# A change to a kernel

A Trainium2 kernel in raw Bass. Each change is traced through the code before it is run; then its result is given, and at the end why.

## The inputs

From the reference program:

~~~python
kernel_name = 'mk_gnn_resnorm_d4_gnn_r16_0a25a1'
~~~

The reference program's inputs, by name, type and shape:

~~~text
x: float32 [3125, 256]
src: int32 [53125]
dst: int32 [53125]
edge_type_3: int32 [53125]
edge_type_8: int32 [53125]
edge_weight: float32 [53125]
node_type_4: int32 [3125]
L0_gnn_W: float32 [256, 256]
L0_gnn_M: float32 [256, 256]
L1_gnn_W0: float32 [256, 256]
L1_gnn_al0: float32 [4, 64]
L1_gnn_ar0: float32 [4, 64]
L1_gnn_b0: float32 [256]
L1_gnn_W1: float32 [256, 256]
L1_gnn_al1: float32 [4, 64]
L1_gnn_ar1: float32 [4, 64]
L1_gnn_b1: float32 [256]
L2_gnn_W_Q: float32 [3, 4, 8, 32, 32]
L2_gnn_W_K: float32 [3, 4, 8, 32, 32]
L2_gnn_W_V: float32 [3, 4, 8, 32, 32]
L2_gnn_W_E: float32 [3, 3, 8, 32, 32]
L2_gnn_mu: float32 [3, 8, 3]
L2_gnn_Wo: float32 [3, 256, 256]
L2_gnn_bo: float32 [3, 256]
L2_gnn_ln1_g: float32 [3, 256]
L2_gnn_ln1_b: float32 [3, 256]
L2_gnn_ln2_g: float32 [3, 256]
L2_gnn_ln2_b: float32 [3, 256]
L2_gnn_w1: float32 [3, 256, 1024]
L2_gnn_b1: float32 [3, 1024]
L2_gnn_w2: float32 [3, 1024, 256]
L2_gnn_b2: float32 [3, 256]
L2_gnn_out_g: float32 [256]
L2_gnn_out_b: float32 [256]
L3_gnn_weight: float32 [8, 8192]
~~~

## The kernel

This version passes the check below. Parts that the changes do not touch are left out, as marked.

~~~python
from collections import namedtuple
from contextlib import ExitStack, contextmanager
import numpy as np
import concourse.bass as bass
from concourse import mybir
F32 = mybir.dt.float32
BF16 = mybir.dt.bfloat16
I32 = mybir.dt.int32
ALU = mybir.AluOpType
ACT = mybir.ActivationFunctionType
AX = mybir.AxisListType
P = 128
N = 3125
D = 256
# ... lines 15 to 18 left out
HD = 8
# ... lines 20 to 57 left out
    def wait(self, at=None):
# ... lines 59 to 74 left out
def build(nc, io):
# ... lines 76 to 97 left out
    ident = keep("ident", [P, P])
# ... lines 99 to 101 left out
    X = keep("X", [P, T + 1, D])
# ... lines 103 to 112 left out
                    def sb(self, name, shape, dt=F32):
                        return st.enter_context(nc.sbuf_tensor(nc.make_name(name, True), shape, dt))
# ... lines 115 to 131 left out
    with stage() as s:
        s_c, s_z, s_i = s.sem("c"), s.sem("z"), s.sem("i")
        io_i = s.sb("io_i", [P, P], I32)
        io_p = s.sb("io_p", [P, 1], I32)
        with nc.Block() as blk:
            @blk.gpsimd
            def _(e):
                nc.gpsimd.iota(io_i[:, :], pattern=[[1, P]], base=0, channel_multiplier=0).then_inc(s_i, 1)
                nc.gpsimd.iota(io_p[:, :], pattern=[[0, 1]], base=0, channel_multiplier=1).then_inc(s_i, 1)
                nc.gpsimd.memset(ident[:, :], 0.0).then_inc(s_z, 1)
                e.wait_ge(s_z, 1)
                nc.gpsimd.affine_select(out=ident[:, :], in_=ident[:, :], compare_op=ALU.not_equal, fill=1.0,
                                        base=0, pattern=[[-1, P]], channel_multiplier=1).then_inc(s_c, 1)
            @blk.vector
            def _(e):
                nc.vector.memset(eps_c[:, :], EPS)
                nc.vector.memset(X[:, T - 1:, :], 0.0)
# ... lines 149 to 152 left out
                nc.vector.tensor_copy(ident_b[:, :], ident[:, :])
    with ExitStack() as sorting:
# ... lines 155 to 159 left out
        with stage() as s:
# ... lines 161 to 168 left out
            with nc.Block() as blk:
                @blk.scalar
                def _(e):
# ... lines 172 to 180 left out
                    e.dma_start(X[:, 0:T - 1, :], io["x"][0:(T - 1) * P, :].rearrange("(t p) d -> p t d", p=P)
                                ).then_inc(s_d, 16)
                    e.dma_start(X[0:TAIL, T - 1, :], io["x"][(T - 1) * P:N, :]).then_inc(s_d, 16)
# ... lines 184 to 237 left out
                def _(e):
                    e.wait_ge(s_r, 1)
                    for f in range(7):
                        for g in range(RG):
                            last = nc.tensor.transpose(ptr[f][:, g * RP:(g + 1) * RP],
                                                       rows[:, f, g * EP:(g + 1) * EP], ident[0:RP, 0:RP])
                        last.then_inc(s_t, 1)
        pref = skeep("pref", [P, T, EJ + 1])
        with stage() as s:
# ... lines 247 to 249 left out
            with nc.Block() as blk:
# ... lines 251 to 271 left out
                def _(e):
                    e.sem_inc(s_e, 2)
                    def step(u, par, i):
                        e.wait_ge(s_m, u + 3)
                        nc.scalar.copy(pref[:, :, bass.ds(u * SORT_J + 1, SORT_J)],
                                       pc[par][:, 0:SORT_J * T].rearrange("p (j t) -> p t j", t=T)).then_inc(s_e, 1)
                    steps(e, NSORT, step)
        with stage() as s:
# ... lines 280 to 321 left out
            pt = [s.ps(f"pt{k}", [P, 8, P], BF16) for k in range(2)]
            pl = s.ps("pl", [EP, 512])
            px = s.ps("px", [P, 512])
            py = s.ps("py", [P, 512])
# ... lines 326 to 334 left out
            with nc.Block() as blk:
# ... lines 336 to 367 left out
                def _(e):
# ... lines 369 to 379 left out
                    def turn(u):
# ... lines 381 to 383 left out
                        for k in range(SORT_J):
                            last = nc.tensor.transpose(pt[k // 8][:, k % 8, 0:EP], oh[:, k, :], ident_b[0:EP, 0:EP])
                        last.then_inc(s_t, 1)
                    def rows(u):
                        if u:
                            e.wait_ge(s_xe, u)
                        for h in range(2):
                            last = nc.tensor.transpose(px[:, h * P:(h + 1) * P], X[:, u, h * P:(h + 1) * P], ident[:, :])
                        last.then_inc(s_xt, 1)
                    def tables_of(u):
# ... lines 394 to 399 left out
                        if u == 2:
                            e.wait_ge(s_ts, 1)
                            e.wait_ge(s_tr, 1)
                            nc.tensor.transpose(pty[:, 0:T], ty_r[:, :], ident[0:T, 0:T]).then_inc(s_tt, 1)
# ... lines 404 to 429 left out
                def _(e):
                    def rows(t):
                        e.wait_ge(s_pw, t + 1)
                        nc.scalar.copy(H[:, t, :] if t < T else beyond_h[:, :], pw[:, 0:D]).then_inc(s_ew, 1)
# ... lines 434 to 436 left out
                        nc.scalar.copy(ys[:, t % 2, :], py[:, 0:D]).then_inc(s_ey, 1)
# ... lines 438 to 446 left out
                    def turned(u):
# ... lines 448 to 450 left out
                        for k in range(2):
                            last = nc.scalar.copy(oht[:, u % 2, 8 * k:8 * k + 8, 0:EP], pt[k][:, :, 0:EP])
                        last.then_inc(s_a, 1)
                    def columns(u):
                        e.wait_ge(s_xt, u + 1)
                        nc.scalar.copy(xT[:, u % 2, :], px[:, 0:D]).then_inc(s_xe, 1)
# ... lines 457 to 471 left out
                def _(e):
# ... lines 473 to 475 left out
                    nc.vector.tensor_reduce(tot[:, :], pref[:, :, 1:EJ + 1], AX.X, ALU.add).then_inc(s_tp, 1)
# ... lines 477 to 491 left out
                    for u in range(NSORT):
# ... lines 493 to 495 left out
                        if u == 0:
                            e.wait_ge(s_up, 4)
                            B.do(nc.vector.tensor_tensor(own[:, 0, :], send[0:T, 1:T + 1], ident[0:T, 0:T], ALU.mult))
                            B.do(nc.vector.tensor_copy(qp_f[:, :], q_i[:, 0:PAIRS]))
                            B.step(nc.vector.tensor_copy(q_f[:, :], q_i[:, :]))
                            B.step(nc.vector.tensor_reduce(ends[:, 0:1], own[:, 0, :], AX.X, ALU.add))
                            nc.vector.tensor_scalar(q_f[:, :], q_f[:, :], ends[:, 0:1], None, ALU.is_ge).then_inc(s_qt, 1)
                        if u == 2:
# ... lines 504 to 510 left out
                            B.step(nc.vector.tensor_tensor(own[:, 1, :], pend[0:T, :], ident[0:T, 0:T], ALU.mult))
                            B.step(nc.vector.tensor_reduce(ends[:, 1:2], own[:, 1, :], AX.X, ALU.add))
# ... lines 513 to 548 left out
                        L.step(nc.vector.tensor_reduce(spos[:, :], sel[:, :, :], AX.X, ALU.add))
# ... lines 550 to 597 left out
    ORDER_V_DOTS = order("s0 W0 P6 s1 R0 W1 P7 s2 t D1 s3 A0 R1 W2 D2 s4 A1 W3 D3 A2 s5 R2 A3 s6 A4 s7 R3 A5")
    ORDER_V_SUMS = order("W0 P12 P13 W1 P14 P15 W2 t D1 A0 A1 D2 A2 W3 A3 D3 A4 A5 B A6 A7 A8 A9 A10 A11 L")
    ORDER_T_DOTS = order("l G0 C1 h3 G1 h4 G2 h5 h6 G3 h7 G4 C3 C4 G5 C5 n0 G6 n1 G7 n2")
    ORDER_T_SUMS = order("l G0 C1 G1 Q0 Q1 G2 Q2 Q3 G3 G4 C3 G5 C4 C5 G6 G7")
    def attend(Qs, heads, row, at_k, idx, table, scratch, lay, plus=None):
# ... lines 603 to 616 left out
        with stage() as s:
# ... lines 618 to 634 left out
            tail = scratch[:, scratch.shape[1] - 3 * P:]
            FR, S1 = tail[:, 0:2 * P], tail[:, 2 * P:3 * P]
# ... lines 637 to 661 left out
            with nc.Block() as blk:
# ... lines 663 to 672 left out
                def _(e):
                    for w in range(nw):
                        for q in range(quads(w)):
                            if dots and w >= RW - 1:
                                e.wait_ge(s_pp, (w + 3 - RW) * NU + QU * (q + 1))
                            elif w >= RW:
# ... lines 679 to 689 left out
                def _(e):
# ... lines 691 to 719 left out
                    def T1(w):
# ... lines 721 to 723 left out
                        nc.tensor.transpose(sc_t, scw[:, w % 2, :, :].rearrange("p h c -> p (h c)"), ident[:, :]).then_inc(s_T1, 1)
# ... lines 725 to 728 left out
                    def T5(w):
                        e.wait_ge(s_eg, w + 1)
                        last = nc.tensor.transpose(ex_t, S1, ident[:, :])
# ... lines 732 to 740 left out
                    def agg(w, n):
# ... lines 742 to 747 left out
                        elif n % QU == 0:
# ... lines 749 to 758 left out
                    for r in range(nw + 2):
                        for kind, p in order_t:
                            if kind == "l" and r + 1 < nw:
                                tn = tiles(r + 1)
                            elif kind == "Q" and 0 < r < nw and p < quads(r):
                                qrows(r, tl, p)
                            elif kind == "h" and 0 < r < nw:
                                qhalf(r, tl, p)
                            elif kind == "n" and r + 1 < nw:
                                qhalf(r + 1, tn, p)
                            elif kind == "G" and r >= 2:
# ... lines 770 to 772 left out
                            elif kind == "C" and 0 < r <= nw:
# ... lines 774 to 776 left out
                def _(e):
# ... lines 778 to 793 left out
                    def own_share(w):
                        e.wait_ge(s_ex, w + 1)
                        for c in (WC - 2, WC - 1):
                            for h in range(HD):
                                v = one(w, c, h * HW, (h + 1) * HW)
                                last = nc.scalar.activation(v, v, ACT.Copy, scale=one(w, c, D + h, D + h + 1))
                        last.then_inc(s_mp, 1)
                    def weights(w):
# ... lines 802 to 806 left out
                        if dots:
                            e.wait_ge(s_T5, w + 1)
                            nc.scalar.copy(span(w, 0, NEAR, D, W8), ex[:, 0:NEAR, :])
                            nc.scalar.copy(span(w, NEAR, WC, D, W8), ex[:, NEAR:WC, :]).then_inc(s_ex, 1)
                        else:
                            e.wait_ge(s_fac, w + 1)
                            nc.scalar.copy(span(w, 0, WC, D, W8), ex).then_inc(s_ex, 1)
                            nc.scalar.copy(facs[:, w % 2, :], fac).then_inc(s_fc, 1)
                    def factors(w):
                        e.wait_ge(s_fac, w + 1)
                        nc.scalar.copy(facs[:, w % 2, :], fac).then_inc(s_fc, 1)
# ... lines 818 to 835 left out
                def _(e):
# ... lines 837 to 854 left out
                    def red(w, q):
                        e.wait_ge(s_mul, 3 + w * NP + 2 * q + 2)
                        nc.vector.tensor_reduce(scw[:, w % 2, :, 4 * q:4 * q + 4].rearrange("p h c -> p c h"),
                                                prod[:, q % 2, :, :].rearrange("p c (h x) -> p c h x", h=HD),
                                                AX.X, ALU.add).then_inc(s_red, 1)
                    def leaky(w):
# ... lines 861 to 864 left out
                        nc.vector.tensor_reduce(sc, pq[0][:, 0:3 * P].rearrange("p (c r h) -> p h c r", r=3, h=HD), AX.X, ALU.add
# ... lines 866 to 934 left out
                    for r in range(nw + 2):
                        b = r - 2
                        for kind, p in order_v:
                            if kind == "s" and r < nw:
                                dot(r, p)
                            elif kind == "R" and r < nw:
                                red(r, p)
                            elif kind == "L" and r < nw:
                                leaky(r)
                            elif kind == "B" and r < T:
                                residual(r)
                            elif kind == "D" and 0 < r <= nw:
                                (D1, D2, D3)[p - 1](r - 1)
                            elif kind == "W" and b >= 0 and p < quads(b):
                                weigh(b, 4 * p, 4 * p + (2 if dots and p == NQ - 1 else 4)).then_inc(s_m, 1)
                            elif kind == "P" and b >= 1:
                                add(b - 1, tl, p)
                            elif kind == "t" and b >= 0:
                                tl = tiles(b)
                                rescale(b, tl)
                            elif kind == "A" and b >= 0 and p < count(b):
# ... lines 956 to 962 left out
    def sum_edges(idx, table, lo_s, tile_, w_s=None, sort=None):
        with stage() as s:
# ... lines 965 to 1003 left out
            with nc.Block() as blk:
# ... lines 1005 to 1054 left out
                def _(e):
                    if sort:
                        e.wait_ge(s_in, 32)
                        for k, f in enumerate((F_SRC, F_LO, F_DST, F_I8, F_W)):
                            for g, n in enumerate(LNS):
                                last = nc.tensor.transpose(pp[k][:, g * P:g * P + n], field(rt, g, n, f), ident[0:n, 0:n])
# ... lines 1061 to 1068 left out
                        for k, f in enumerate((F_I3, F_LO, F_DST)):
                            if k:
                                e.wait_ge(s_pv, k)
                            for g, n in enumerate(LN):
                                last = nc.tensor.transpose(pp[(k + 7) % 8][:, g * P:g * P + n], field(rtp, g, n, f), ident[0:n, 0:n])
# ... lines 1074 to 1101 left out
                def _(e):
                    if sort:
                        nc.scalar.copy(acc[:, :, 0:D], H[:, :, :]).then_inc(s_h, 1)
                        e.wait_ge(s_in, 32)
                        col = rt[:, :, :].rearrange("p g (e f) -> p g e f", f=REC)[:, :, :, F_LO]
                        nc.scalar.copy(lo_b[:, 0:LG - 1, :], col[:, 0:LG - 1, :])
                        nc.scalar.copy(lo_b[0:LNS[-1], LG - 1, :], col[0:LNS[-1], LG - 1, :]).then_inc(s_lo, 1)
                        e.wait_ge(s_ip, 64)
                        col = rtp.rearrange("p g (e f) -> p g e f", f=REC)[:, :, :, F_LO]
                        nc.scalar.copy(lo_bp[:, 0:LG - 1, :], col[:, 0:LG - 1, :])
                        nc.scalar.copy(lo_bp[0:LN[-1], LG - 1, :], col[0:LN[-1], LG - 1, :]).then_inc(s_lop, 1)
# ... lines 1113 to 1116 left out
                        nc.scalar.copy(dsth, bc(dstp[:, :].rearrange("p (w c) -> p w c", c=WC), 2, HD)).then_inc(s_xp, 1)
# ... lines 1118 to 1136 left out
                def _(e):
                    if sort:
# ... lines 1139 to 1149 left out
                        L.do(nc.vector.tensor_scalar(neg_i[:, :], ident[:, :], -1.0, None, ALU.mult))
# ... lines 1151 to 1154 left out
                        L.do(nc.vector.tensor_copy(change[:, 0:1], ident[:, 0:1]))
                        L.do(nc.vector.tensor_tensor(change[:, 1:P], ident[:, 1:P], ident[:, 0:P - 1], ALU.subtract))
# ... lines 1157 to 1230 left out
    def z_stage(first, name, Qs):
        src = X if first else H
        ok = lambda t: 0 <= t < T
        with stage() as s:
# ... lines 1235 to 1250 left out
            (s_w, s_ww, s_v, s_va, s_sq, s_rs, s_x, s_t, s_xe, s_m, s_z, s_er, s_y, s_z0, s_ez) = (s.sem(n) for n in (
                "w", "ww", "v", "va", "sq", "rs", "x", "t", "xe", "m", "z", "er", "y", "z0", "ez"))
            with nc.Block() as blk:
                @blk.sync
                def _(e):
# ... lines 1256 to 1259 left out
                    for t in range(T):
                        e.wait_ge(s_z, t + 1)
# ... lines 1262 to 1270 left out
                def _(e):
                    for u in range(T + 1):
                        if ok(u):
# ... lines 1274 to 1276 left out
                            for h in range(2):
                                last = nc.tensor.transpose(px[u % 2][:, h * P:(h + 1) * P], src[:, u, h * P:(h + 1) * P], ident[:, :])
# ... lines 1279 to 1291 left out
                def _(e):
                    for u in range(-1, T + 4):
# ... lines 1294 to 1303 left out
                        if ok(t):
# ... lines 1305 to 1307 left out
                            nc.scalar.copy(xT[:, t % 2, :], px[t % 2][:, 0:D]).then_inc(s_xe, 1)
                        t = u - 3
                        if ok(t):
# ... lines 1311 to 1313 left out
                            nc.scalar.copy(zs[:, t % 3, :], po[t % 2][:, 0:W8]).then_inc(s_z, 1)
                            nc.scalar.copy(er[:, t, :], po[t % 2][:, W8:WZ]).then_inc(s_er, 1)
                @blk.vector
                def _(e):
# ... lines 1318 to 1321 left out
                    for u in range(-1, T + 2):
                        if first:
                            if ok(u):
                                L.step(nc.vector.scalar_tensor_tensor(X[:, u, :], acc[:, u, 0:D], 0.0, X[:, u, :], ALU.max, ALU.add))
                                L.step(nc.vector.bn_stats(st[:, u % 2, :], X[:, u, :]))
                                nc.vector.bn_aggr(mv[:, u, :], st[:, u % 2, :]).then_inc(s_va, 1)
                            t = u - 1
                            if ok(t):
# ... lines 1330 to 1333 left out
                                nc.vector.tensor_scalar(X[:, t, :], X[:, t, :], mv[:, t, 0:1], rs[:, t:t + 1],
                                                        ALU.subtract, ALU.mult).then_inc(s_x, 1)
                        else:
                            t = u + 1
                            if ok(t):
                                for h in range(4):
                                    c = slice(h * D // 4, (h + 1) * D // 4)
# ... lines 1341 to 1348 left out
                        if u == 1:
                            e.wait_ge(s_w, 48)
                            for j in range(2):
                                a = W[:, :, D + j * HD:D + j * HD + 4]
                                L.step(nc.vector.tensor_tensor(wp[:, :, :], W[:, :, 0:D], bc(ab[:, j, :], 1, 2), ALU.mult))
                                L.step(nc.vector.tensor_reduce(a, wp[:, :, :].rearrange("p k (h x) -> p k h x", h=4), AX.X, ALU.add))
# ... lines 1355 to 1361 left out
    def gnn1(src_i, lay):
        for first, name, plus in ((True, "0", (X, io["L1_gnn_b0"])), (False, "1", (H, io["L1_gnn_b1"]))):
            with ExitStack() as es:
                Qs = es.enter_context(nc.sbuf_tensor(nc.make_name("Qs", True), [P, T, 3, HD], BF16))
                z_stage(first, name, Qs)
                scratch = es.enter_context(nc.sbuf_tensor(nc.make_name("scratch", True), [P, (2 * WC + 3) * P], F32))
                attend(Qs, 4, W8, D, src_i, tab_z, scratch, lay, plus)
    NE, HW = 3, D // HD
    KW = (2 + NE) * HW
    HALFS = range(2)
    NR = 8
    FB = 4 * D // P
    HBANKS = [range(0, 3), range(3, 6), range(6, 8)]
    def dense_stage(l, nxt, Qs=None, idx8_i=None, w_s=None, lay=None, lo_s=None, tile_=None):
        front, end = l is not None, nxt is None
        with stage() as s:
            steps_ = range(-1 if front else -2, T + 11)
            ok = lambda t: 0 <= t < T
            tail = [s.ps(f"tail{k}", [P, 512]) for k in range(4)]
            s_v, s_xm, s_f, s_xt, s_gm, s_kv, s_q, s_h, s_z, s_q0 = (s.sem(n) for n in (
                "v", "xm", "f", "xt", "gm", "kv", "q", "h", "z", "q0"))
            s_sq = s.sem("sq")
            if front:
# ... lines 1385 to 1398 left out
                pac = s.ps("pac", [P, 512])
                pbe = s.ps("pbe", [P, 512])
                ph = [s.ps(f"ph{k}", [P, 512]) for k in range(2)]
                NG = 4 if end else 2
# ... lines 1403 to 1405 left out
                (s_wo, s_gb, s_w1, s_w2, s_n, s_ta, s_xa, s_b, s_hb, s_pb, s_va, s_rc, s_l1, s_r1, s_tc, s_xc, s_d, s_ge, s_e,
# ... lines 1407 to 1415 left out
            if not end:
                W = s.sb("W", [P, HD, KW])
                WK = s.sb("WK", [P, HD, HW])
                WKT = s.sb("WKT", [HW, HD, P])
                WE = s.sb("WE", [HW, NE, HD, HW])
                mus = s.sb("mus", [P, HD, NE])
                q1 = s.sb("q1", [P, D])
                room = (X[:, :, :].rearrange("p t d -> p (t d)") if front else s.sb("room", [P, 26 * D])[:, :])
                xm = room[:, 0:8 * D].rearrange("p (b h m x) -> p b h m x", b=2, h=HD, m=NT)
                xT = room[:, 8 * D:16 * D].rearrange("p (b h n) -> p b h n", b=2, h=HD)
                kv = room[:, 16 * D:26 * D].rearrange("p (b c h x) -> p b c h x", b=2, h=HD, x=HW)
                s_wp, s_wq, s_mu, s_t, s_e2, s_m2, s_wt = (s.sem(n) for n in ("wp", "wq", "mu", "t", "e2", "m2", "wt"))
                s_o = [s.sem("o0"), s.sem("o1")]
# ... lines 1429 to 1442 stand in the diff
            if front:
                n_va, n_sq = {}, {}
                c = d = 0
                for u in steps_:
                    k0, k1 = kinds(u)
                    c, d = c + k1 - k0, d + (k1 > k0)
                    n_va[u], n_sq[u] = c, d
            with nc.Block() as blk:
                @blk.sync
                def _(e):
# ... lines 1453 to 1456 left out
                    if front:
# ... lines 1458 to 1471 left out
                        for k, name in ((6, "out_g"), (7, "out_b")):
                            if end:
                                e.dma_start(rows[:, k, :], io["L2_gnn_" + name].unsqueeze(0).to_broadcast([P, D])).then_inc(s_g2, 16)
                    if not end:
                        for t in range(NT) if not front else ():
                            e.dma_start(WK[t * HW:(t + 1) * HW, :, :],
# ... lines 1478 to 1484 left out
                        for t in range(NT):
                            for name, a in (("W_Q", 0), ("W_V", HW)):
                                e.dma_start(W[t * HW:(t + 1) * HW, :, a:a + HW],
                                            io["L2_gnn_" + name][nxt, t, :, :, :].rearrange("h d x -> d h x")).then_inc(s_wq, 16)
                    else:
                        e.dma_start(X[:, 0:T, :].rearrange("p t d -> p (t d)"), keep_x).then_inc(s_kx, 16)
                        e.dma_start(idx8_i[:, :], keep_i8).then_inc(s_kx, 16)
# ... lines 1492 to 1502 stand in the diff
                        e.dma_start(lay.pen[:, :, :].rearrange("p w e -> p (w e)"), keep_pen).then_inc(s_kt, 16)
                        e.dma_start(lay.link[:, :, :].rearrange("p w e -> p (w e)"), keep_link).then_inc(s_kt, 16)
                    for t in range(T):
                        if not front and t % 5 == 0:
                            e.wait_ge(s_h, t + 5)
                            e.dma_start(keep_x[:, t * D:(t + 5) * D], H[:, t:t + 5, :].rearrange("p t d -> p (t d)")).then_inc(s_kx, 16)
                        if not end:
# ... lines 1510 to 1519 left out
                        else:
                            e.wait_ge(s_cd, 2 * t + 2)
                            e.wait_ge(s_ca, 2 * t + 2)
                            e.dma_start(tab_h.rearrange("(r t p) d -> p r t d", r=NR, p=P)[:, :, t, :], hs[:, t % NHS, :, :]
                                        ).then_inc(s_ho[t % NHS], 16)
                    if not end:
# ... lines 1526 to 1531 left out
                            e.wait_ge(s_kh, 16 * (T // KT))
                    else:
                        e.wait_ge(s_kt, 32)
                        for k in range(NHS):
# ... lines 1536 to 1543 stand in the diff
                            if t == 0:
                                e.wait_ge(s_bo, 16)
                            if t % KT == 0:
                                e.wait_ge(s_hl[t // KT], 16)
                            nc.gpsimd.tensor_tensor(H[:, t, :], H[:, t, :], bo, ALU.add).then_inc(s_hb, 1)
                        t = u - 2
                        if not end and ok(t):
                            e.wait_ge(s_xa if front else s_y, t + 1)
                            nc.gpsimd.memset(acc[:, t, :], 0.0)
                        t = u - 8
                        if end and ok(t):
                            e.wait_ge(s_x, t + 1)
                            nc.gpsimd.tensor_copy(acc[:, t, 0:D], X[:, t, :])
# ... lines 1557 to 1565 left out
                        if not end and ok(t):
# ... lines 1567 to 1569 left out
                            nc.gpsimd.tensor_tensor(
                                xm[:, t % 2, :, :, :], bc(H[:, t, :].rearrange("p (h x) -> p h x", h=HD), 2, NT),
                                bc(bc(masks[:, t, :], 1, HD), 3, HW), ALU.mult).then_inc(s_xm, 1)
                @blk.tensor
                def _(e):
                    def A(t):
                        e.wait_ge(s_n, t + 1)
                        if ok(t - 3):
                            e.wait_ge(s_xc, t - 2)
                        elif t >= 1:
                            e.wait_ge(s_xa, t)
                        for h in HALFS:
                            last = nc.tensor.transpose(pac[:, h * P:(h + 1) * P], acc[:, t, h * P:(h + 1) * P], ident[:, :])
                        last.then_inc(s_ta, 1)
                    def B(t):
                        if t == 0:
                            e.wait_ge(s_wo, 16)
                        e.wait_ge(s_xa, t + 1)
                        if ok(t - 4):
                            e.wait_ge(s_pe, t - 3)
                        elif t >= 1:
                            e.wait_ge(s_pb, t)
                        for h in HALFS:
                            last = nc.tensor.matmul(pbe[:, 0:D], xa[:, t % 2, h * P:(h + 1) * P], Wo[:, h, :],
                                                    start=(h == 0), stop=(h == 1))
                        last.then_inc(s_b, 1)
                    def C(t):
                        e.wait_ge(s_l1, t + 1)
                        if ok(t + 2):
                            e.wait_ge(s_xa, t + 3)
                        else:
                            e.wait_ge(s_xc, t)
                        for h in HALFS:
                            last = nc.tensor.transpose(pac[:, h * P:(h + 1) * P], H[:, t, h * P:(h + 1) * P], ident[:, :])
                        last.then_inc(s_tc, 1)
                    def D_(t, g):
                        if t == 0 and g == 0:
                            e.wait_ge(s_w1, 32)
                        e.wait_ge(s_xc, t + 1)
                        if t >= 1:
                            e.wait_ge(s_ge, 2 * t - 1 + g)
                        for f in range(4):
                            for h in HALFS:
# ... lines 1613 to 1628 left out
                    def F_(t, k):
# ... lines 1630 to 1632 left out
                        for j in range(4):
                            last = nc.tensor.transpose(pt[:, j * P:(j + 1) * P],
                                                       xm[:, t % 2, 4 * k + j, :, :].rearrange("p m x -> p (m x)"), ident[:, :])
                        last.then_inc(s_f, 1)
                    def G(t):
# ... lines 1638 to 1641 left out
                        for k, hd in enumerate(HBANKS):
                            if t >= 1:
                                e.wait_ge(s_kv, 3 * t - 2 + k)
                            for j, h in enumerate(hd):
                                last = nc.tensor.matmul(po[k][:, j * KW:(j + 1) * KW], xT[:, t % 2, h, :], W[:, h, :],
                                                        start=True, stop=True)
                            last.then_inc(s_gm, 1)
                    def FX(t):
                        e.wait_ge(s_x, t + 1)
# ... lines 1651 to 1669 stand in the diff
                            for h in range(HD):
                                last = nc.tensor.transpose(tail[h // 4][0:HW, (h % 4) * P:(h % 4 + 1) * P], WK[:, h, :], ident[:, :])
                                if h % 4 == 3:
                                    last.then_inc(s_t, 1)
                        if not end and u == 4:
                            e.wait_ge(s_e2, 2)
                            for h in range(HD):
                                last = nc.tensor.matmul(tail[2 + h // 4][:, (h % 4) * P:(h % 4) * P + NE * HW], WKT[:, h, :],
                                                        WE[:, :, h, :], start=True, stop=True)
                                if h % 4 == 3:
                                    last.then_inc(s_m2, 1)
                        if front:
                            if ok(u):
                                A(u)
                            if ok(u - 3):
                                D_(u - 3, 0)
                            if ok(u - 1):
                                B(u - 1)
# ... lines 1688 to 1695 stand in the diff
                            if ok(u - 2):
                                C(u - 2)
                        if not end and ok(u - 6):
# ... lines 1699 to 1712 stand in the diff
                def _(e):
                    if front and not end:
                        for t in range(NT):
                            e.dma_start(WK[t * HW:(t + 1) * HW, :, :],
                                        io["L2_gnn_W_K"][nxt, t, :, :, :].rearrange("h d x -> d h x")).then_inc(s_wp, 16)
# ... lines 1718 to 1720 left out
                    def EA(t):
# ... lines 1722 to 1724 left out
                        nc.scalar.copy(xa[:, t % 2, :], pac[:, 0:D]).then_inc(s_xa, 1)
# ... lines 1726 to 1741 left out
                    def EC(t):
# ... lines 1743 to 1745 left out
                        nc.scalar.copy(xc[:, t % 2, :], pac[:, 0:D]).then_inc(s_xc, 1)
                    def EF(t, k):
# ... lines 1748 to 1750 left out
                        nc.scalar.copy(xT[:, t % 2, 4 * k:4 * k + 4, :].rearrange("p h n -> p (h n)"), pt[:, :]).then_inc(s_xt, 1)
                    def KV(t):
# ... lines 1753 to 1755 left out
                        for k, hd in enumerate(HBANKS):
                            e.wait_ge(s_gm, 3 * t + k + 1)
                            nc.scalar.copy(kv[:, t % 2, :, hd[0]:hd[-1] + 1, :].rearrange("p c h x -> p h c x"),
                                           heads_of(k).rearrange("p h (c x) -> p h c x", x=HW)).then_inc(s_kv, 1)
                        e.wait_ge(s_kv, 3 * t + 3)
                        nc.scalar.copy(Qs[:, t, 0, :], kv[:, t % 2, 0, :, :].rearrange("p h x -> p (h x)")).then_inc(s_q0, 1)
                    def EX(t):
# ... lines 1763 to 1776 stand in the diff
                            e.wait_ge(s_y, t + 1)
                            nc.scalar.activation(Z[:, t % 3, :], Y[:, t % 3, :], ACT.Relu, scale=-1.0).then_inc(s_z0, 1)
                            e.wait_ge(s_z0, t + 1)
                            nc.scalar.activation(Z[:, t % 3, :], Z[:, t % 3, :], ACT.Exp, scale=-1.0).then_inc(s_ez, 1)
# ... lines 1781 to 1784 left out
                        if not end and u == 3:
                            for k in range(2):
                                e.wait_ge(s_t, k + 1)
                                nc.scalar.copy(WKT[:, 4 * k:4 * k + 4, :].rearrange("p j x -> p (j x)"), tail[k][0:HW, :]
                                               ).then_inc(s_e2, 1)
                        if front:
                            if ok(u):
                                EA(u)
                            if ok(u - 3):
                                if u == 3:
                                    e.wait_ge(s_w1, 32)
                                GE(u - 3, 0)
                            SQ(u)
                        if not end and ok(u - 6):
                            EF(u - 6, 0)
                        if end and ok(u - 9):
                            H3(u - 9, 1)
                        if front:
                            if ok(u - 3):
                                GE(u - 3, 1)
                            if ok(u - 2):
                                EC(u - 2)
                        if not end and ok(u - 6):
                            EF(u - 6, 1)
                        if end and ok(u - 8):
                            EX(u - 8)
                        if not end and ok(u - 7):
                            KV(u - 7)
                        if end and ok(u - 9):
                            H3(u - 9, 3)
                @blk.vector
                def _(e):
                    L = Link(e, s_v)
                    def N(t):
                        nc.vector.tensor_tensor(acc[:, t, 0:D].rearrange("p (h x) -> p h x", h=HD),
                                                acc[:, t, 0:D].rearrange("p (h x) -> p h x", h=HD),
                                                bc(r[:, t, :], 2, HW), ALU.mult).then_inc(s_n, 1)
# ... lines 1822 to 1824 left out
                        nc.vector.tensor_tensor(q1[:, :], q0, Qs[:, t, 0, :], ALU.subtract).then_inc(s_q, 1)
                        e.wait_ge(s_q, t + 1)
                        L.step(nc.vector.tensor_copy(Qs[:, t, 1, :], q1[:, :]))
                        L.step(nc.vector.tensor_tensor(Qs[:, t, 2, :], q1[:, :], Qs[:, t, 1, :], ALU.subtract))
                    def H3(t, c):
# ... lines 1830 to 1838 stand in the diff
                    else:
                        L.step(nc.vector.tensor_scalar(r[:, :, :], acc[:, 0:T, D:W8], 0.5, None, ALU.max))
                        L.step(nc.vector.reciprocal(r[:, :, :], r[:, :, :]))
                    for u in steps_:
                        if not end and u == 4:
                            e.wait_ge(s_mu, 16)
                            L.step(nc.vector.tensor_scalar(mus[:, :, :], mus[:, :, :], float(HW) ** -0.5, None, ALU.mult))
                        if not end and u == 5:
                            for k in range(2):
                                e.wait_ge(s_m2, k + 1)
                                nc.vector.tensor_tensor(
                                    W[:, 4 * k:4 * k + 4, 2 * HW:KW].rearrange("p h (t x) -> p h t x", t=NE),
                                    tail[2 + k][:, :].rearrange("p (h y) -> p h y", h=4)[:, :, 0:NE * HW].rearrange(
                                        "p h (t x) -> p h t x", t=NE),
                                    bc(mus[:, 4 * k:4 * k + 4, :], 3, HW), ALU.mult).then_inc(s_wt, 1)
                        if front:
# ... lines 1855 to 1864 left out
                            if end and ok(t3):
                                L.do(nc.vector.bn_stats(st[:, 2, :], H[:, t3, :]))
                            if end and ok(t4):
                                L.do(nc.vector.bn_stats(st[:, 3, :], X[:, t4, :]))
# ... lines 1869 to 1880 left out
                        if not front:
                            t = u + 1
                            if ok(t):
                                for h in range(4):
                                    c = slice(h * D // 4, (h + 1) * D // 4)
# ... lines 1886 to 1888 left out
                            if ok(u):
# ... lines 1890 to 1892 left out
                                L.step(nc.vector.scalar_tensor_tensor(X[:, u, :], Y[:, u % 3, :], -1.0, X[:, u, :],
                                                                      ALU.add, ALU.add))
                                L.step(nc.vector.bn_stats(st[:, u % 2, :], X[:, u, :]))
                                nc.vector.bn_aggr(mv[:, u, :], st[:, u % 2, :]).then_inc(s_va, 1)
                            if u >= 5 and u % 5 == 0 and u <= T:
# ... lines 1898 to 1900 left out
                                for t in range(u - 5, u):
                                    nc.vector.tensor_scalar(H[:, t, :], X[:, t, :], mv[:, t, 0:1], rs0[:, t:t + 1],
                                                            ALU.subtract, ALU.mult).then_inc(s_h, 1)
                        if not end and ok(u - 8):
                            QR(u - 8)
                        if end and ok(u - 9):
                            H3(u - 9, 0)
                        if front and k1 > k0:
# ... lines 1909 to 1926 left out
                            if end and ok(t3):
                                first_half(t3, 2, og)
                            if end and ok(t4):
                                nc.vector.tensor_scalar(X[:, t4, :], X[:, t4, :], mva[:, par, 3, 0:1], rs[:, par, 3:4],
# ... lines 1931 to 1936 left out
                            if end and ok(t3):
# ... lines 1938 to 1941 left out
                                nc.vector.tensor_tensor(X[:, t3, :], X[:, t3, :], H[:, t3, :], ALU.add).then_inc(s_x3, 1)
                                e.wait_ge(s_x3, t3 + 1)
                            if end and ok(te):
                                e.wait_ge(s_h, te + 1)
                        if end and ok(u - 9):
                            H3(u - 9, 2)
    def gnn2(lay):
        for l in range(3):
            with ExitStack() as es:
# ... lines 1951 to 1955 left out
                attend(Qs, HD, D + W8, W8, idx3_i, tab_kv, X[:, :, :].rearrange("p t d -> p (t d)"), lay)
    def gnn3():
# ... lines 1958 to 1964 left out
        with stage() as s:
# ... lines 1966 to 1971 left out
            with nc.Block() as blk:
                @blk.sync
                def _(e):
                    for g in range(NG):
                        if g < NG - 1:
                            e.wait_ge(s_x, KT * g + KT)
                            e.dma_start(out[g * KT * P:(g + 1) * KT * P, :].rearrange("(t p) d -> p t d", p=P),
                                        X[:, g * KT:(g + 1) * KT, :]).then_inc(s_o, 16)
                        else:
                            e.wait_ge(s_x, T - OWN)
                            e.dma_start(out[g * KT * P:(T - OWN) * P, :].rearrange("(t p) d -> p t d", p=P),
                                        X[:, g * KT:T - OWN, :]).then_inc(s_o, 16)
                            e.wait_ge(s_y, OWN)
                            e.dma_start(out[(T - OWN) * P:(T - 1) * P, :].rearrange("(t p) d -> p t d", p=P),
                                        X[:, T - OWN:T - 1, :]).then_inc(s_o, 16)
                            e.dma_start(out[(T - 1) * P:N, :], X[0:TAIL, T - 1, :]).then_inc(s_o, 16)
                    e.wait_ge(s_o, 16 * (NG + 2))
                @blk.scalar
                def _(e):
# ... lines 1991 to 1994 left out
                    def apply(g):
                        e.wait_ge(s_rs, 2 * g + 2)
                        for t in range(g * KT, min((g + 1) * KT, T - OWN)):
                            nc.scalar.activation(X[:, t, :], acc[:, t, 0:D], ACT.Identity, scale=rs[:, t:t + 1], bias=nb[:, t:t + 1]
# ... lines 1999 to 2005 left out
                def _(e):
# ... lines 2007 to 2013 left out
                    def scales(g):
                        c = slice(g * KT, (g + 1) * KT)
# ... lines 2016 to 2025 left out
                    for t in range(T - OWN, T):
                        nc.vector.tensor_scalar(X[:, t, :], acc[:, t, 0:D], mv[:, t, 0:1], rs[:, t:t + 1],
# ... lines 2028 to 2055 left out
~~~

## The check

Each version is built for the chip and then run in the instruction-level simulator with its race detector on. The run must end, and the outputs must be finite and agree with the reference within bounds. A version can fail by a data race, a semaphore race, a deadlock, NaN or inf, wrong values, a read of memory that it has not written, or a refusal by the build. The simulator fills memory that was never written with NaN and refuses most reads of bytes that still belong to an earlier tile.

## Change 1, to the kernel above

~~~diff
--- before.py
+++ after.py
@@ -1429,14 +1429,14 @@
                 pt, po = tail[0], tail[1:4]
             else:
                 NHS = 5
-                W3 = s.sb("W3", [P, 2, NR, P])
+                W3 = s.sb("W3", [P, 2, NR, HW])
                 hs = s.sb("hs", [P, NHS, NR, D])
                 xx = s.sb("xx", [P, 2, D])
                 s_kx, s_w3, s_x, s_x3, s_y, s_fx, s_xx, s_g3, s_cd, s_ca = (
                     s.sem(n) for n in ("kx", "w3", "x", "x3", "y", "fx", "xx", "g3", "cd", "ca"))
                 s_kt = s.sem("kt")
                 s_ho = [s.sem(f"ho{k}") for k in range(NHS)]
-                pt, p3 = tail[0], tail[1:4]
+                p3 = tail
             def kinds(u):
                 k = [n for n, d in enumerate((1, 5, 6, 7) if end else (1, 5)) if ok(u - d)]
                 return (k[0], k[-1] + 1) if k else (0, 0)
@@ -1492,11 +1492,10 @@
                         e.dma_start(w_s[:, :], keep_w).then_inc(s_kx, 16)
                         e.dma_start(lo_s[:, :], keep_lo).then_inc(s_kt, 16)
                         e.dma_start(tile_[:, :], keep_ts).then_inc(s_kt, 16)
-                        e.wait_ge(s_z, 1)
                         for c in range(4):
                             for h in HALFS:
                                 a = io["L3_gnn_weight"].rearrange("r (b i o) -> b i r o", b=HD, i=HW)[4 * h + c]
-                                e.dma_start(W3[c * HW:(c + 1) * HW, h, :, c * HW:(c + 1) * HW], a).then_inc(s_w3, 16)
+                                e.dma_start(W3[c * HW:(c + 1) * HW, h, :, :], a).then_inc(s_w3, 16)
                     if not front:
                         e.dma_start(lay.tile[:, :], keep_tp).then_inc(s_kt, 16)
                         e.dma_start(lay.lo[:, :], keep_lp).then_inc(s_kt, 16)
@@ -1536,8 +1535,6 @@
                             e.wait_ge(s_ho[k], 16 * (T // NHS))
                 @blk.gpsimd
                 def _(e):
-                    if end:
-                        nc.gpsimd.memset(W3[:, :, :, :], 0.0).then_inc(s_z, 1)
                     for u in steps_:
                         if front and ok(u + 1):
                             t = u + 1
@@ -1651,19 +1648,22 @@
                         if t >= 1:
                             e.wait_ge(s_xx, t)
                         for h in HALFS:
-                            last = nc.tensor.transpose(pt[:, h * P:(h + 1) * P], X[:, t, h * P:(h + 1) * P], ident[:, :])
+                            last = nc.tensor.transpose(pac[:, D + h * P:D + (h + 1) * P], X[:, t, h * P:(h + 1) * P], ident[:, :])
                         last.then_inc(s_fx, 1)
-                    def GX(t, c):
-                        if t == 0 and c == 0:
+                    def GX(t):
+                        if t == 0:
                             e.wait_ge(s_w3, 128)
                         e.wait_ge(s_xx, t + 1)
-                        n = 4 * t + c - 3
-                        if n >= 0:
-                            e.wait_ge(s_ca if n % 2 else s_cd, n // 2 + 1)
-                        h, j = c // 2, c % 2
-                        nc.tensor.matmul(p3[(4 * t + c) % 3][:, :], xx[:, t % 2, h * P:(h + 1) * P],
-                                         W3[:, h, 4 * j:4 * j + 4, :].rearrange("p r x -> p (r x)"), start=True, stop=True
-                                         ).then_inc(s_g3, 1)
+                        if t >= 1:
+                            e.wait_ge(s_cd, 2 * t)
+                            e.wait_ge(s_ca, 2 * t)
+                        for h in HALFS:
+                            for c in range(4):
+                                g = slice(c * HW, (c + 1) * HW)
+                                last = nc.tensor.matmul(p3[c][:, h * D:(h + 1) * D], xx[g, t % 2, h * P:(h + 1) * P],
+                                                        W3[g, h, :, :].rearrange("p r x -> p (r x)"), start=True, stop=True)
+                                if h:
+                                    last.then_inc(s_g3, 1)
                     for u in steps_:
                         if not end and u == 3:
                             e.wait_ge(s_wp, 16 * (NT + NE))
@@ -1688,8 +1688,7 @@
                         if not end and ok(u - 6):
                             F_(u - 6, 0)
                         if end and ok(u - 9):
-                            GX(u - 9, 0)
-                            GX(u - 9, 1)
+                            GX(u - 9)
                         if front:
                             if ok(u - 3):
                                 D_(u - 3, 1)
@@ -1699,14 +1698,12 @@
                             F_(u - 6, 1)
                         if end and ok(u - 8):
                             FX(u - 8)
-                        if end and ok(u - 9):
-                            GX(u - 9, 2)
                         if not end and ok(u - 7):
                             G(u - 7)
                         if front and ok(u - 4):
                             E_(u - 4)
-                        if end and ok(u - 9):
-                            GX(u - 9, 3)
+                def relations(t, c):
+                    return hs[:, t % NHS, :, :].rearrange("p r (h b x) -> p h b r x", h=2, b=4)[:, :, c, :, :]
                 def heads_of(k):
                     return po[k][:, 0:len(HBANKS[k]) * KW].rearrange("p (h c) -> p h c", c=KW)
                 @blk.scalar
@@ -1763,14 +1760,12 @@
                         e.wait_ge(s_fx, t + 1)
                         if t >= 2:
                             e.wait_ge(s_g3, 4 * t - 4)
-                        nc.scalar.copy(xx[:, t % 2, :], pt[:, 0:D]).then_inc(s_xx, 1)
+                        nc.scalar.copy(xx[:, t % 2, :], pac[:, D:2 * D]).then_inc(s_xx, 1)
                     def H3(t, c):
                         e.wait_ge(s_g3, 4 * t + c + 1)
                         if t >= NHS:
                             e.wait_ge(s_ho[t % NHS], 16 * (t // NHS))
-                        h, j = c // 2, c % 2
-                        nc.scalar.copy(hs[:, t % NHS, 4 * j:4 * j + 4, h * P:(h + 1) * P],
-                                       p3[(4 * t + c) % 3][:, :].rearrange("p (r x) -> p r x", r=4)).then_inc(s_ca, 1)
+                        nc.scalar.copy(relations(t, c), p3[c][:, :].rearrange("p (h r x) -> p h r x", h=2, r=NR)).then_inc(s_ca, 1)
                     for u in steps_:
                         t = u + 1
                         if not front and ok(t):
@@ -1830,9 +1825,8 @@
                         e.wait_ge(s_g3, 4 * t + c + 1)
                         if t >= NHS:
                             e.wait_ge(s_ho[t % NHS], 16 * (t // NHS))
-                        h, j = c // 2, c % 2
-                        nc.vector.tensor_copy(hs[:, t % NHS, 4 * j:4 * j + 4, h * P:(h + 1) * P],
-                                              p3[(4 * t + c) % 3][:, :].rearrange("p (r x) -> p r x", r=4)).then_inc(s_cd, 1)
+                        nc.vector.tensor_copy(relations(t, c), p3[c][:, :].rearrange("p (h r x) -> p h r x", h=2, r=NR)
+                                              ).then_inc(s_cd, 1)
                     if front:
                         L.step(nc.vector.tensor_scalar(r[:, :, :], acc[:, 0:T, D:W8], 1e-10, None, ALU.add))
                         L.step(nc.vector.reciprocal(r[:, :, :], r[:, :, :]))
~~~

### Trace

1. The hunks, in order.
 - Allocation: `W3` shrinks from `[P, 2, NR, P]` to `[P, 2, NR, HW]`; `pt` disappears for `end` and `p3 = tail` has four banks.
 - Sync queue: the wait on `s_z` goes, and eight DMAs fill dense W3 blocks.
 - gpsimd: the W3 memset with its `s_z` increment goes.
 - Tensor: `FX` writes `pac[:, D:2D]` instead of tail[0]. `GX(t)` becomes eight matmuls over 32 partitions each. The loop calls GX once, and `relations` is added.
 - Scalar: `EX` reads `pac[:, D:2 * D]`, and H3 copies p3[c] through `relations`.
 - Vector: H3 changes likewise.

2. Does anything of W3 stay unwritten once the memset is gone? For each c in 0..3 and each h, the DMA writes `W3[c * HW:(c + 1) * HW, h, :, :]`. Here HW = 32, so 4 x 32 = 128 partitions and both h are filled, each block [32, 8, 32]. The source indexed by `[4 * h + c]` is i, r, o = [32, 8, 32], so the shapes agree. Eight DMAs of 16 make 128, and GX(0) waits `e.wait_ge(s_w3, 128)`. Every byte is landed before it is read. The removed `s_z` pair guarded only memset against DMA; the printed `s_z` waits that remain in the dense stage belong to other branches.

3. Is the new matmul legal and numerically the same? The stationary operand is `xx[g, t % 2, ...]`, [32, 128], and the moving one is `W3[g, h]`, [32, 256]. Both start at 0, 32, 64 or 96, which the Trainium skill's TensorE page lists as row tile positions. The output `p3[c][:, h * D:(h + 1) * D]` is 256 fp32, and the two halves fill 512 fp32, one bank. Previously the zero blocks removed the other heads' terms; now the contraction covers only the 32 channels of head 4h+c. The values agree. Each half uses start and stop once, so the second start clearing bits loses no data. Row tiles c write distinct banks, so different row tiles never share one.

4. Do the increments and waits of p3 balance? Four increments per t come at h = 1, in order c = 0..3. H3(t, c) waits 4t + c + 1: for t = 0 this is 1, 2, 3, 4, and for t = 24 it is 97..100. Bank c then holds both halves, since h = 0 was issued earlier and matmuls complete in program order. GX(t) waits `s_cd >= 2t` and `s_ca >= 2t`: the vector engine does c = 0, 2 and the scalar engine c = 1, 3, so all four banks of t - 1 are drained. At t = 12 both waits are 24. EX(t) waits `s_g3 >= 4t - 4`, which means GX(t - 2) is done before xx[t % 2] is overwritten. This closes.

5. Can the new GX wait deadlock? In round u the tensor queue reaches GX(u-9), which needs H3(u-10, 0..3) and EX(u-9). These stand in round u-1 of the vector and scalar queues, and depend on FX(u-9) and GX(u-10) of tensor round u-1. No cycle appears among the printed lines.

6. `relations` views hs as p, r, (h b x), h=2, b=4, x=32, and selects b = c, giving p, h, r, x = [128, 2, 8, 32]. The source p3[c] viewed as (h r x) is the same shape. Column h*128 + c*32 + x is head 4h+c, as it must be. The four c cover hs entirely before the store, which waits for 2t + 2 on both counters.

7. The remaining new access is the sharing of `pac`. Its columns 0..255 hold the A and C transposes, read by EA and EC; columns 256..511 now hold FX, read by EX. `[P, 512]` fp32 is 2 KiB, so both halves lie in one bank, over all four quadrants. Is FX ordered after the ScalarE read of the lower half? Tensor round u runs A(u), D_, B, GX, D_, then C(u-2), FX(u-8), E_(u-4). FX's whole wait list is `e.wait_ge(s_x, t + 1)` and, from t = 1, `e.wait_ge(s_xx, t)`.

8. Take u = 12. C(10) transposes into pac[:, 0:256] and increments `s_tc`. EC(10) on the scalar queue then reads `pac[:, 0:D]` and increments `s_xc` to 11. The next tensor instructions are FX(4): `s_x >= 5` and `s_xx >= 4`. `s_xx = 4` comes from EX(3), in scalar round 11, ahead of EC(10) in the scalar queue. `s_x` concerns the normalised X[:, 4], not EC(10). Neither implies `s_xc >= 11`. Thus TensorE may write columns 256..511 while ScalarE reads columns 0..255 of the same bank. The first such pair is u = 8: FX(0) waits only `s_x >= 1`, against EC(6).

9. Is the reverse pair ordered? After FX(4), EX(4) reads `pac[:, D:2 * D]`. The tensor queue goes on through E_(8) to A(13), whose waits are `s_n >= 14` and `s_xc >= 11`. That proves EC(10) done, but EX(4) stands after EC(10) on the scalar queue, so EX(4) may still be reading while A(13) writes columns 0..255. No `s_xx` wait stands in A, and none in C. E_'s waits are left out, but it is an unchanged step and predates this sharing; even if it closed this pair, it sits after FX and could not close step 8.

10. Do disjoint columns save it? The Trainium skill's PSUM page says two engines on one bank and quadrant at once raise a collision even at disjoint columns, TensorE write against ScalarE read included. Before the change FX had its own bank, tail[0], so the `s_xx` wait sufficed. Now the A/C handshake on `s_xa`/`s_xc` and the FX handshake on `s_xx` each guard their own half, and neither orders FX(u-8) after EC(u-2) or A(u+1) after EX(u-8).

11. Weighing: W3 coverage, row tiles, counts, and layout all close. The unordered access is FX(u-8) against EC(u-2), first at u = 8 and repeated every round both exist, with A(u+1) against EX(u-8) beside it. The values would come out right if timing were kind, so the forecast is a data race by PSUM bank conflict on `pac`. The residual doubt is whether the check compares banks or only bytes.

Verdict before the run: it fails with a data race (chance of passing: 23 in 100).

### Result

The version failed with a data race.

~~~text
PsumBankConflict: PSUM bank conflict (core 0): Activation READ(pac_102863) and the earlier PE WRITE(pac_102863) both use PSUM bank 4, partitions 0-31, and nothing orders them: the earlier instruction is PE instruction #13287 and engine Activation is only synchronized with PE instructions through #13285.
Prior Instruction I-103442 :  PE Matmult out=[dt.float32@pac_102863_set+384:[[512, 128], [1, 128]]] in=[dt.float32@ident_set:[[128, 128], [1, 128]], dt.float32@X_set+128:[[6656, 128], [1, 128]]] start_tensor_calc=True stop_tensor_calc=True is_transpose=True tile_size=(128, 128) tile_position=(0, 0)  update:S[fx_102903]++1
Current Instruction I-104743 : ACT TensorCopy wait:S[d_102891]>=10 out=[dt.float32@xc_102857_set:[[512, 128], [1, 256]]] in=[dt.float32@pac_102863_set:[[512, 128], [1, 256]]]  update:S[xc_102890]++1
~~~

## Trying a fix

Steps 8 and 9 found this fault. PE #13287 is FX(0)'s second transpose, at pac+384; the Activation read waiting `S[d]>=10` is likely EC(6), synchronized only through C(6)'s #13285. Both directions need waits; FX moves behind E_, next to A's existing `s_xc` wait.

~~~diff
--- before.py
+++ after.py
@@ -1572,4 +1572,6 @@
                     def A(t):
                         e.wait_ge(s_n, t + 1)
+                        if end and ok(t - 9):
+                            e.wait_ge(s_xx, t - 8)
                         if ok(t - 3):
                             e.wait_ge(s_xc, t - 2)
@@ -1593,4 +1595,6 @@
                     def C(t):
                         e.wait_ge(s_l1, t + 1)
+                        if end and ok(t - 7):
+                            e.wait_ge(s_xx, t - 6)
                         if ok(t + 2):
                             e.wait_ge(s_xa, t + 3)
@@ -1646,4 +1650,5 @@
                     def FX(t):
                         e.wait_ge(s_x, t + 1)
+                        e.wait_ge(s_xc, min(t + 7, T))
                         if t >= 1:
                             e.wait_ge(s_xx, t)
@@ -1697,10 +1702,10 @@
                         if not end and ok(u - 6):
                             F_(u - 6, 1)
-                        if end and ok(u - 8):
-                            FX(u - 8)
                         if not end and ok(u - 7):
                             G(u - 7)
                         if front and ok(u - 4):
                             E_(u - 4)
+                        if end and ok(u - 8):
+                            FX(u - 8)
                 def relations(t, c):
                     return hs[:, t % NHS, :, :].rearrange("p r (h b x) -> p h b r x", h=2, b=4)[:, :, c, :, :]
~~~

FX(u-8) now follows EC(u-2), whose count is capped at T; A(u+1) and C(u-1) follow EX(u-8). A(u+1) already required EC(u-2), so FX after E_ adds little cycle risk. EX(u-8) needs only FX(u-8) and GX(u-10), both issued by then. Left-out waits in E_, SQ and EC, and a second fault in the row-tiled GX or the four-dimensional copies, are the remaining doubts. A pass is likely. Chance of passing: 85 in 100.

The patched version passed the check.

The pass confirms that ordering FX(u-8) after EC(u-2), and A(u+1) and C(u-1) after EX(u-8), closes the bank conflict, and no second fault showed; no chip run was made. The patch cures the fault and keeps the change's dense W3. It gives up the overlap of FX with EC and of A with EX. C's new wait adds no order, for C(23) and C(24) either: GX(t - 7), earlier in the same round of the tensor queue, already waits for `s_xx >= t - 6`. No run tested moving FX behind E_ alone.

## Why change 1 failed

The deciding rule is in the Trainium skill's PSUM page: accesses by two engines are kept apart by bank and quadrant, whatever the columns. Before the change FX had a bank of its own, tail[0], and the `s_xx` wait was enough for it.

On a chip harm comes whenever the two accesses overlap in time: the PSUM page measures errors for a TensorE write against a ScalarE read on one bank and quadrant. No chip run is shown.

The trace in hindsight. Step 8 decided it, naming FX(0) against EC(6) at u = 8. Step 2 is false in "the printed `s_z` waits that remain in the dense stage": the only printed one, `e.wait_ge(s_z, 1)`, was removed, so none remains.

Step 8 rested on left-out lines for the waits of EC and the producer of `s_x`; the result confirms that no order reaches EC through them. The result also settles step 11's doubt: the check compares banks, not only bytes.

Step 9's second pair, A(u+1) against EX(u-8), was not reported by the run. The patched version orders it, since A now waits on `s_xx` for that EX.

To carry over. When a change moves a transpose or matmul output into unused columns of a PSUM tensor that other steps use, check that its accesses are ordered, in both directions, against those that a different engine makes to the same bank and quadrant, whatever the columns.
